# Third-layer expert output Y spread over four PSUM banks in the looped chunks, with looser bank-reuse waits on TensorE

A Trainium2 kernel in raw Bass, reviewed for correctness before it was run.

## The reference

~~~python
import numpy as np
import jax
import jax.numpy as jnp
def _softmax(x, axis=-1):
    return jax.nn.softmax(x, axis=axis)
def _gelu(x):
    return jax.nn.gelu(x, approximate=True)
def _silu(x):
    return jax.nn.silu(x)
def _sigmoid(x):
    return jax.nn.sigmoid(x)
def _layernorm(x, axis=-1, eps=1e-05):
    m = jnp.mean(x, axis=axis, keepdims=True)
    v = jnp.var(x, axis=axis, keepdims=True)
    return (x - m) / jnp.sqrt(v + eps)
def _scatter_add(tgt, idx, src, axis=0):
    return tgt.at[idx].add(src)
def _segment_sum(src, seg, n):
    return jax.ops.segment_sum(src, seg, n)
kernel_name = 'mk_seq_preln_d1_jaxref_r8_a54337'
def setup_inputs(seed: int=0):
    np.random.seed(seed)
    _w = jnp.asarray
    def _L0_attn_setup():
        import jax, jax.numpy as jnp
        import numpy as np
        DEPTH = 2
        DIM = 128
        SDIM = 32
        B = 32
        S = 64
        EPS = 1e-05
        def _run_selective_scan(x, Wd, bd, Wi, bi, A_log, Wo, bo):
            delta = jax.nn.softplus(jnp.einsum('bsd,dn->bsn', x, Wd) + bd)
            u = jnp.einsum('bsd,dn->bsn', x, Wi) + bi
            decay = jnp.exp(-delta * jax.nn.softplus(A_log))
            drive = delta * u
            def step(h, t):
                d, g = t
                h = d * h + g
                return (h, h)
            h0 = jnp.zeros((x.shape[0], Wd.shape[1]), x.dtype)
            final, hs = jax.lax.scan(step, h0, (decay.swapaxes(0, 1), drive.swapaxes(0, 1)))
            hs = hs.swapaxes(0, 1)
            y = jnp.einsum('bsn,nd->bsd', hs, Wo) + bo
            return (y, final)
        def _reference_tuple_inner(shot_embeddings, Wd, bd, Wi, bi, A_log, Wo, bo, Ws, bs, gamma, beta):
            hidden = shot_embeddings
            class_state = None
            for l in range(Wd.shape[0]):
                hidden, state = _run_selective_scan(hidden, Wd[l], bd[l], Wi[l], bi[l], A_log[l], Wo[l], bo[l])
                class_state = jnp.einsum('bn,nd->bd', state, Ws[l]) + bs[l]
                hidden = hidden + class_state[:, None, :]
            pooled = class_state + hidden.mean(axis=1)
            mu = pooled.mean(axis=-1, keepdims=True)
            var = pooled.var(axis=-1, keepdims=True)
            class_repr = (pooled - mu) / jnp.sqrt(var + EPS) * gamma + beta
            return (class_repr, hidden)
        key = jax.random.key(seed)
        ks = jax.random.split(key, 10)
        sc = 0.02
        return {'shot_embeddings': jax.random.normal(ks[0], (B, S, DIM), jnp.float32), 'Wd': jax.random.normal(ks[1], (DEPTH, DIM, SDIM), jnp.float32) * sc, 'bd': jnp.zeros((DEPTH, SDIM), jnp.float32), 'Wi': jax.random.normal(ks[2], (DEPTH, DIM, SDIM), jnp.float32) * sc, 'bi': jnp.zeros((DEPTH, SDIM), jnp.float32), 'A_log': jax.random.normal(ks[3], (DEPTH, SDIM), jnp.float32), 'Wo': jax.random.normal(ks[4], (DEPTH, SDIM, DIM), jnp.float32) * sc, 'bo': jnp.zeros((DEPTH, DIM), jnp.float32), 'Ws': jax.random.normal(ks[5], (DEPTH, SDIM, DIM), jnp.float32) * sc, 'bs': jnp.zeros((DEPTH, DIM), jnp.float32), 'gamma': jnp.ones((DIM,), jnp.float32), 'beta': jnp.zeros((DIM,), jnp.float32)}
    _L0_attn_in = _L0_attn_setup()
    def _L0_ffn_setup():
        import jax, jax.numpy as jnp
        import numpy as np
        B, S, D, O, E, K = (2, 256, 128, 128, 8, 2)
        key = jax.random.key(seed)
        ks = jax.random.split(key, 6)
        def w(k, shape, fan_in):
            return jax.random.normal(k, shape, jnp.float32) * fan_in ** (-0.5)
        return {'x': jax.random.normal(ks[0], (B, S, D), jnp.float32), 'gate_w': w(ks[1], (E, D), D), 'gate_b': jnp.zeros((E,), jnp.float32), 'w1': w(ks[2], (E, D, O), D), 'b1': jnp.zeros((E, O), jnp.float32), 'w2': w(ks[3], (E, O, O), O), 'b2': jnp.zeros((E, O), jnp.float32), 'w3': w(ks[4], (E, O, O), O), 'b3': jnp.zeros((E, O), jnp.float32)}
    _L0_ffn_in = _L0_ffn_setup()
    _d = {'L0_attn_shot_embeddings': _L0_attn_in['shot_embeddings'], 'L0_attn_Wd': _L0_attn_in['Wd'], 'L0_attn_bd': _L0_attn_in['bd'], 'L0_attn_Wi': _L0_attn_in['Wi'], 'L0_attn_bi': _L0_attn_in['bi'], 'L0_attn_A_log': _L0_attn_in['A_log'], 'L0_attn_Wo': _L0_attn_in['Wo'], 'L0_attn_bo': _L0_attn_in['bo'], 'L0_attn_Ws': _L0_attn_in['Ws'], 'L0_attn_bs': _L0_attn_in['bs'], 'L0_attn_gamma': _L0_attn_in['gamma'], 'L0_attn_beta': _L0_attn_in['beta'], 'L0_ffn_gate_w': _L0_ffn_in['gate_w'], 'L0_ffn_gate_b': _L0_ffn_in['gate_b'], 'L0_ffn_w1': _L0_ffn_in['w1'], 'L0_ffn_b1': _L0_ffn_in['b1'], 'L0_ffn_w2': _L0_ffn_in['w2'], 'L0_ffn_b2': _L0_ffn_in['b2'], 'L0_ffn_w3': _L0_ffn_in['w3'], 'L0_ffn_b3': _L0_ffn_in['b3']}
    _x0 = _d['L0_attn_shot_embeddings']
    _d['L0_attn_shot_embeddings'] = jax.random.normal(jax.random.fold_in(jax.random.key(seed), 1), (4, 512, 128), dtype=_x0.dtype)
    del _x0
    return _d
def reference(L0_attn_shot_embeddings, L0_attn_Wd, L0_attn_bd, L0_attn_Wi, L0_attn_bi, L0_attn_A_log, L0_attn_Wo, L0_attn_bo, L0_attn_Ws, L0_attn_bs, L0_attn_gamma, L0_attn_beta, L0_ffn_gate_w, L0_ffn_gate_b, L0_ffn_w1, L0_ffn_b1, L0_ffn_w2, L0_ffn_b2, L0_ffn_w3, L0_ffn_b3):
    def _L0_attn_ref(shot_embeddings, Wd, bd, Wi, bi, A_log, Wo, bo, Ws, bs, gamma, beta):
        import jax, jax.numpy as jnp
        import numpy as np
        DEPTH = 2
        DIM = 128
        SDIM = 32
        B = 32
        S = 64
        EPS = 1e-05
        def _run_selective_scan(x, Wd, bd, Wi, bi, A_log, Wo, bo):
            delta = jax.nn.softplus(jnp.einsum('bsd,dn->bsn', x, Wd) + bd)
            u = jnp.einsum('bsd,dn->bsn', x, Wi) + bi
            decay = jnp.exp(-delta * jax.nn.softplus(A_log))
            drive = delta * u
            def step(h, t):
                d, g = t
                h = d * h + g
                return (h, h)
            h0 = jnp.zeros((x.shape[0], Wd.shape[1]), x.dtype)
            final, hs = jax.lax.scan(step, h0, (decay.swapaxes(0, 1), drive.swapaxes(0, 1)))
            hs = hs.swapaxes(0, 1)
            y = jnp.einsum('bsn,nd->bsd', hs, Wo) + bo
            return (y, final)
        def _reference_tuple_inner(shot_embeddings, Wd, bd, Wi, bi, A_log, Wo, bo, Ws, bs, gamma, beta):
            hidden = shot_embeddings
            class_state = None
            for l in range(Wd.shape[0]):
                hidden, state = _run_selective_scan(hidden, Wd[l], bd[l], Wi[l], bi[l], A_log[l], Wo[l], bo[l])
                class_state = jnp.einsum('bn,nd->bd', state, Ws[l]) + bs[l]
                hidden = hidden + class_state[:, None, :]
            pooled = class_state + hidden.mean(axis=1)
            mu = pooled.mean(axis=-1, keepdims=True)
            var = pooled.var(axis=-1, keepdims=True)
            class_repr = (pooled - mu) / jnp.sqrt(var + EPS) * gamma + beta
            return (class_repr, hidden)
        return _reference_tuple_inner(shot_embeddings, Wd, bd, Wi, bi, A_log, Wo, bo, Ws, bs, gamma, beta)[1]
    def _L0_ffn_ref(x, gate_w, gate_b, w1, b1, w2, b2, w3, b3):
        import jax, jax.numpy as jnp
        import numpy as np
        B, S, D, O, E, K = (2, 256, 128, 128, 8, 2)
        probs = jax.nn.softmax(x @ gate_w.T + gate_b, axis=-1)
        _, topi = jax.lax.top_k(probs, K)
        onehot = jax.nn.one_hot(topi, E, dtype=probs.dtype)
        cw = jnp.einsum('bske,bsk->bse', onehot, probs[..., :K])
        out = jnp.zeros(x.shape[:2] + (O,), x.dtype)
        for e in range(E):
            h = jax.nn.relu(x @ w1[e] + b1[e])
            h = jax.nn.relu(h @ w2[e] + b2[e])
            h = h @ w3[e] + b3[e]
            out = out + cw[..., e:e + 1] * h
        return out
    x = L0_attn_shot_embeddings
    x = x + _L0_attn_ref(_layernorm(x, axis=-1), L0_attn_Wd, L0_attn_bd, L0_attn_Wi, L0_attn_bi, L0_attn_A_log, L0_attn_Wo, L0_attn_bo, L0_attn_Ws, L0_attn_bs, L0_attn_gamma, L0_attn_beta)
    x = x + _L0_ffn_ref(_layernorm(x, axis=-1), L0_ffn_gate_w, L0_ffn_gate_b, L0_ffn_w1, L0_ffn_b1, L0_ffn_w2, L0_ffn_b2, L0_ffn_w3, L0_ffn_b3)
    return x
_drawn_inputs = setup_inputs
def setup_inputs(seed=0):
    import zlib
    import numpy as np
    out = dict(_drawn_inputs(seed))
    spreads = {'L0_attn_bd': (0.0, 2.0),
     'L0_attn_bi': (0.0, 0.1),
     'L0_attn_bo': (0.0, 0.1),
     'L0_attn_bs': (0.0, 0.1),
     'L0_attn_gamma': (1.0, 0.2),
     'L0_attn_beta': (0.0, 0.1),
     'L0_ffn_gate_b': (0.0, 0.1),
     'L0_ffn_b1': (0.0, 0.744),
     'L0_ffn_b2': (0.0, 0.517),
     'L0_ffn_b3': (0.0, 0.353)}
    factors = {'L0_attn_Wd': 30.323}
    for name, (base, spread) in spreads.items():
        noise = np.random.default_rng([zlib.crc32(name.encode()), seed]).standard_normal(out[name].shape)
        drawn = base * np.exp(spread * noise) if base else spread * noise
        out[name] = jnp.asarray(drawn.astype(out[name].dtype))
    for name, factor in factors.items():
        out[name] = (out[name] * factor).astype(out[name].dtype)
    return out
~~~

## The kernel before

This version passed the check below.

Parts that the change does not touch are left out, as marked.

~~~python
from contextlib import ExitStack
import concourse.bass as bass
from concourse import mybir
F32 = mybir.dt.float32
F16 = mybir.dt.float16
ALU = mybir.AluOpType
ACT = mybir.ActivationFunctionType
AX = mybir.AxisListType
P = 128
B, S, D = 4, 512, 128
N = 32
L = 2
E = 8
J = S // P
ITEMS = J * E
EPS = 1e-5
WARM = (9, 0, 8)
AHEAD = 2
LAG2, LAG3 = 2, 4
DEPTH = 4
NORM_ACT, NORM_POOL, NORM_VECTOR = ((0,), (0, 1)), ((3,), (2, 3)), (1, 2)
GROUPS = ((0, 1), (1, J))
POOL_L2 = [(0, 2, 4, 6, 7), (0, 1, 2, 4, 6), (0, 2, 4, 6)]
GSTEPS = 18
CAP = 20.0
FAR = -1e30
R_BO, R_BS, R_BD, R_BI, R_A = 0, L, 2 * L, 3 * L, 4 * L
ROWS_SCAN = 5 * L
R_B1, R_B2, R_GW = ROWS_SCAN, ROWS_SCAN + E, ROWS_SCAN + 2 * E
ROWS_FFN = 3 * E
ROWS = ROWS_SCAN + ROWS_FFN
def program(nc, x_in, Wd, bd, Wi, bi, A_log, Wo, bo, Ws, bs, gate_w, gate_b, w1, b1, w2, b2, w3, b3, out):
    with ExitStack() as ctx:
        def sb(name, shape, dt=F32):
            return ctx.enter_context(nc.sbuf_tensor(name, shape, dt))
        def sem(name):
            return ctx.enter_context(nc.semaphore(name))
        bank = [ctx.enter_context(nc.psum_tensor(f"bank{i}", [P, 512], F32)) for i in range(8)]
        ZD, ZI = bank[0], bank[1]
        Z2H = [bank[0:2], [bank[7], bank[2]]]
        XT = bank[2:6]
        RB = bank[2]
        PROJ = [*bank[3:6], bank[2]]
        IDLE = bank[5]
        MISC = bank[6]
        WCEN, COMP = bank[7], bank[7]
        TR2 = [bank[7], bank[6], bank[6], bank[7]]
        GATE, CWT, B3P = bank[7], bank[7], [bank[6], bank[6], bank[7], bank[6]]
        Z1, Z2, Y = bank[0:2], bank[3:5], [bank[5], bank[2]]
        ident = sb("ident", [P, P])
        centre = sb("centre", [P, P])
        of_batch = sb("of_batch", [P, B])
        of_tile = sb("of_tile", [B * E, B])
        eps = sb("eps", [P, 1])
        first = sb("first", [P, E])
        rows = sb("rows", [ROWS_SCAN, P])
        rows_ffn = sb("rows_ffn", [ROWS_FFN, P])
        cols = sb("cols", [P, ROWS])
        wdi = sb("wdi", [P, L, 2, N])
        wcen = sb("wcen", [P, 2, N])
        wos0 = sb("wos0", [2 * N, D])
        wosT = sb("wosT", [P, 2, B, N])
        wdi1 = sb("wdi1", [P, 2, B, N])
        bobs = sb("bobs", [P, 2, D])
        bsum1 = sb("bsum1", [P, D])
        bsum0 = sb("bsum0", [P, 1])
        comp = sb("comp", [P, 2, 2, P])
        wos1 = sb("wos1", [P, 2, D])
        wo1 = sb("wo1", [P, B, D])
        ws1 = sb("ws1", [P, B, D])
        const2 = sb("const2", [P, 2])
        bias2 = sb("bias2", [P, 2])
        spa = sb("spa", [P, 4, L])
        nspa = sb("nspa", [P, L])
        gw16 = sb("gw16", [P, 2, E], F16)
        gb = sb("gb", [P, E])
        b3r = sb("b3r", [B * E, D])
        b3d = sb("b3d", [B * E, B, D])
        b3h = sb("b3h", [B * E, B, D], F16)
        b3l = sb("b3l", [B * E, B, D], F16)
        xt = sb("xt", [P, J, B, D])
        stats = sb("stats", [P, B, J, 6])
        var = sb("var", [P, 4, B, J])
        lnv1 = sb("lnv1", [P, B, J])
        rstd1 = sb("rstd1", [P, B, J])
        rexp = sb("rexp", [P, J, B, N])
        rb = sb("rb", [P, S])
        xT = sb("xT", [P, B, S])
        stats2 = sb("stats2", [P, J, B, 6])
        mv = sb("mv", [P, J, B, 2])
        lnv = sb("lnv", [P, J, B])
        rstd = sb("rstd", [P, J, B])
        nmr = sb("nmr", [P, J, B])
        xn = sb("xn", [P, 2, B, D])
        zd = sb("zd", [P, S])
        zi = sb("zi", [P, S])
        lowz = sb("lowz", [P, S])
        expz = sb("expz", [P, S])
        logz = sb("logz", [P, S])
        delta = sb("delta", [P, S])
        decay = sb("decay", [P, S])
# ... lines 102 to 115 left out
        T = J * B
# ... lines 117 to 127 left out
        pr = sb("pr", [P, T, 2])
        cw = sb("cw", [P, T, E])
        cwTh = sb("cwTh", [B * E, J, P], F16)
        cwTl = sb("cwTl", [B * E, J, P], F16)
# ... lines 132 to 141 left out
        a_low, a_act, a_done = sem("a_low"), sem("a_act"), sem("a_done")
        zd_mm, zi_mm, zd_done, zi_done, z_low, z_exp, z_log, z_delta, z_decay, z_drive, scanned = (
            sem(n) for n in ("zd_mm", "zi_mm", "zd_done", "zi_done", "z_low", "z_exp", "z_log", "z_delta", "z_decay",
                             "z_drive", "scanned"))
        bsum_done, const_done, bias_mm, bias_done = (sem(n) for n in ("bsum_done", "const_done", "bias_mm", "bias_done"))
        biased, last_done, proj_mm = sem("biased"), sem("last_done"), sem("proj_mm")
        ln_stat, ln_log, ln_rstd, ln_nmr, norm_act, norm_pool, norm_vector, ln_tr, ln_hi, ln_lo = (
            sem(n) for n in ("ln_stat", "ln_log", "ln_rstd", "ln_nmr", "norm_act", "norm_pool", "norm_vector", "ln_tr", "ln_hi", "ln_lo"))
        gate_mm, gate_step, gate_exp, cwT_mm, cwT_done, b3_mm, b3_added = (
            sem(n) for n in ("gate_mm", "gate_step", "gate_exp", "cwT_mm", "cwT_done", "b3_mm", "b3_added"))
        wh_done, wl_done = sem("wh_done"), sem("wl_done")
        dve = sem("dve")
        z1_mm, z2_mm, y_mm = sem("z1_mm"), sem("z2_mm"), sem("y_mm")
        r1_done, h1_done, l1_done, r2_done, h2_done = (
            sem(n) for n in ("r1_done", "h1_done", "l1_done", "r2_done", "h2_done"))
        l2_pool, l2_dve, y_used = sem("l2_pool"), sem("l2_dve"), sem("y_used")
        b3_split, half_done, stored = sem("b3_split"), sem("half_done"), sem("stored")
        block = ctx.enter_context(nc.Block())
        def at(item, plus=1):
            c, k = item
            return c * E + (k + plus)
        def back(c, k, lag):
            return (c, k - lag) if k >= lag else (c - 1, k - lag + E)
        def real(item):
            c, k = item
            return not isinstance(c, int) or 0 <= c * E + k < ITEMS
        def wait(eng, s, value):
            if not isinstance(value, int) or value > 0:
                eng.wait_ge(s, value)
        def l2_on_pool(c):
            return POOL_L2[c] if isinstance(c, int) and c < AHEAD else POOL_L2[AHEAD]
        def wait_l2(eng, item, plus=1):
            c, k = item[0], item[1] + plus - 1
            if k < 0:
                c, k = c - 1, k + E
            if isinstance(c, int) and c < 0:
                return
            mine, usual = l2_on_pool(c), len(POOL_L2[AHEAD])
            earlier = POOL_L2[:c] if isinstance(c, int) and c < AHEAD else POOL_L2[:AHEAD]
            more = sum(len(e) - usual for e in earlier)
            on_pool = sum(e <= k for e in mine)
            wait(eng, l2_pool, c * usual + (more + on_pool))
            wait(eng, l2_dve, c * (E - usual) + (k + 1 - on_pool - more))
        def over_items(eng, step, lag):
            for c in range(AHEAD):
                for k in range(E):
                    step(c, k)
            with eng.Fori(AHEAD, J) as c:
                for k in range(E):
                    step(c, k)
            for k in range(lag):
                step(J, k)
        def place(c, k):
            return c * E + k if isinstance(c, int) and c < AHEAD else None
        HALVES = [slice(0, S // 2), slice(S // 2, S)]
        def by_batch(psum):
            return psum[:, :].rearrange("p (b d) -> p b d", b=B)
        @block.sync
        def _(sp):
            for b in range(B):
                sp.dma_start(xt[:, :, b, :], x_in[b].rearrange("(j p) d -> p j d", p=P)).then_inc(x_here[b], 16)
            for r, v in ((R_BD, bd), (R_BI, bi), (R_A, A_log)):
                sp.dma_start(rows[r:r + L, :].rearrange("l (b n) -> l b n", b=B),
                             v.unsqueeze(1).to_broadcast([L, B, N])).then_inc(rows_here, 16)
            for r, v in ((R_BO, bo), (R_BS, bs)):
                sp.dma_start(rows[r:r + L, :], v).then_inc(rows_here, 16)
            for i, w in enumerate((w1, w2, w3)):
                sp.dma_start(wf[:, i, :, :], w.rearrange("e d o -> d e o")).then_inc(w_here[i], 16)
            for c in range(J - 1):
                sp.wait_ge(y_used, (c + 1) * E)
                sp.dma_start(out[:, c * P:(c + 1) * P, :].rearrange("b p d -> p b d"), xt[:, c, :, :]).then_inc(stored, 16)
            for n, (s, value) in enumerate(((half_done, 1), (y_used, ITEMS))):
                sp.wait_ge(s, value)
                half = slice(n * B // 2, (n + 1) * B // 2)
                sp.dma_start(out[half, S - P:S, :].rearrange("b p d -> p b d"), xt[:, J - 1, half, :]).then_inc(stored, 16)
            sp.wait_ge(stored, 16 * (J - 1 + 2))
        @block.gpsimd
        def _(pool):
            pool.memset(ident[:, :], 0.0).then_inc(ident_done, 1)
            pool.wait_ge(ident_done, 1)
            pool.affine_select(out=ident[:, :], in_=ident[:, :], compare_op=ALU.not_equal, fill=1.0, base=0,
                               pattern=[[-1, P]], channel_multiplier=1).then_inc(ident_done, 1)
            for w, v in enumerate((Wo, Ws)):
                pool.dma_start(wos1[:, w, :], v[1].partition_broadcast(B)).then_inc(wos1_here, 16)
            for i, v in enumerate((bo, bs)):
                pool.dma_start(bobs[:, i, :], v[1].partition_broadcast(P)).then_inc(bohalfhere, 16)
            for r, v in ((R_B1, b1), (R_B2, b2), (R_GW, gate_w)):
                pool.dma_start(rows_ffn[r - ROWS_SCAN:r - ROWS_SCAN + E, :], v).then_inc(ffn_rows_here, 16)
            pool.dma_start(b3r[:, :], b3.partition_broadcast(B)).then_inc(b3_here, 16)
            pool.dma_start(gb[:, :], gate_b.partition_broadcast(P)).then_inc(gb_here, 16)
            pool.wait_ge(masks_done, 2)
            pool.wait_ge(wos1_here, 32)
            for w, to in enumerate((wo1, ws1)):
                pool.tensor_tensor(to[:, :, :], wos1[:, w, :].unsqueeze(1).to_broadcast([P, B, D]),
                                   of_batch[:, :].unsqueeze(2).to_broadcast([P, B, D]), ALU.mult).then_inc(blocks_done, 1)
            pool.wait_ge(b3_here, 16)
            pool.wait_ge(blocks_done, 2)
            pool.tensor_tensor(b3d[:, :, :], b3r[:, :].unsqueeze(1).to_broadcast([B * E, B, D]),
                               of_tile[:, :].unsqueeze(2).to_broadcast([B * E, B, D]), ALU.mult).then_inc(blocks_done, 1)
            pool.wait_ge(bohalfhere, 32)
            pool.tensor_tensor(bsum1[:, :], bobs[:, 0, :], bobs[:, 1, :], ALU.add).then_inc(biased, 1)
            pool.wait_ge(biased, 1)
            pool.wait_ge(xT_mm, B)
            pool.wait_ge(var_done, 1)
            for j in range(J):
                pool.tensor_tensor(xt[:, j, :, :], xt[:, j, :, :], bsum1[:, :].unsqueeze(1).to_broadcast([P, B, D]), ALU.add).then_inc(biased, 1)
            def low_weights(i):
                pool.wait_ge(wh_done, i + 1)
# ... lines 250 to 252 left out
            def normalise(j):
# ... lines 254 to 256 left out
                for t in NORM_POOL[min(j, 1)]:
                    done = pool.tensor_scalar(xn[:, j % 2, t, :], xt[:, j, t, :], rstd[:, j, t:t + 1], nmr[:, j, t:t + 1],
                                              ALU.mult, ALU.add)
                done.then_inc(norm_pool, 1)
            normalise(0)
            low_weights(2)
            normalise(1)
            def step(c, k):
# ... lines 265 to 267 left out
                if real(item):
                    pool.wait_ge(r1_done, at(item))
                    pool.wait_ge(h1_done, at(item))
                    wait(pool, z2_mm, at(item, 1 - DEPTH))
                    pool.tensor_tensor(l1[:, k % DEPTH, :], r1[:, k % DEPTH, :], h1[:, k % DEPTH, :], ALU.subtract).then_inc(l1_done, 1)
                if place(c, k) == 3:
                    normalise(2)
                item = back(c, k, LAG2)
                if real(item) and item[1] in l2_on_pool(item[0]):
                    q = item[1] % DEPTH
                    pool.wait_ge(h2_done, at(item))
                    wait(pool, y_mm, at(item, 1 - DEPTH))
                    pool.tensor_tensor(l2[:, q, :], r2[:, q, :], h2[:, q, :], ALU.subtract).then_inc(l2_pool, 1)
            over_items(pool, step, LAG2)
        @block.scalar
        def _(act):
# ... lines 284 to 355 left out
            def step(c, k):
                item = (c, k)
                if real(item):
                    act.wait_ge(z1_mm, at(item))
                    wait(act, l1_done, at(item, 1 - DEPTH))
                    bias = cols[:, R_B1 + k:R_B1 + k + 1]
                    act.activation(r1[:, k % DEPTH, :], Z1[k % 2][:, :], ACT.Relu, bias=bias).then_inc(r1_done, 1)
                    wait(act, z2_mm, at(item, 1 - DEPTH))
                    act.activation(h1[:, k % DEPTH, :], Z1[k % 2][:, :], ACT.Relu, bias=bias).then_inc(h1_done, 1)
                item = back(c, k, LAG2)
                if real(item):
                    e = item[1]
                    act.wait_ge(z2_mm, at(item))
                    wait_l2(act, item, 1 - DEPTH)
                    act.activation(r2[:, e % DEPTH, :], Z2[e % 2][:, :], ACT.Relu, bias=cols[:, R_B2 + e:R_B2 + e + 1]).then_inc(r2_done, 1)
                for work, j in meanwhile.get(place(c, k), []):
                    work(j)
            over_items(act, step, LAG2)
        @block.vector
        def _(v):
# ... lines 376 to 384 left out
            v.wait_ge(ident_done, 2)
            v.tensor_scalar(centre[:, :], ident[:, :], -1.0 / D, None, ALU.add).then_inc(centre_done, 1)
            v.tensor_reduce(of_batch[:, :], ident[:, :].rearrange("p (b n) -> p b n", b=B), AX.X, ALU.add).then_inc(masks_done, 1)
            v.tensor_reduce(of_tile[:, :], ident[0:B * E, 0:B * E].rearrange("p (t e) -> p t e", t=B), AX.X, ALU.add).then_inc(masks_done, 1)
            for b in range(B):
                v.wait_ge(x_here[b], 16)
# ... lines 391 to 395 left out
            then(done)
            v.tensor_tensor(var[:, 0, :, :], stats[:, :, :, 2], stats[:, :, :, 5], ALU.add).then_inc(var_done, 1)
            v.tensor_tensor(var[:, 1, :, :], stats[:, :, :, 1], stats[:, :, :, 4], ALU.subtract).then_inc(var_done, 1)
            v.wait_ge(var_done, 2)
            v.tensor_tensor(var[:, 2, :, :], var[:, 1, :, :], var[:, 1, :, :], ALU.mult).then_inc(var_done, 1)
            v.wait_ge(var_done, 3)
            v.scalar_tensor_tensor(var[:, 3, :, :], var[:, 2, :, :], D / 4.0, var[:, 0, :, :], ALU.mult, ALU.add).then_inc(var_done, 1)
            v.tensor_copy(wdi1[:, :, :, :], wdi[:, 1, :, :].unsqueeze(2).to_broadcast([P, 2, B, N]))
            v.wait_ge(wosT_mm, 1)
# ... lines 405 to 407 left out
            for l in range(L):
                if l == 0:
                    v.wait_ge(zd_mm, 1)
                    for i, h in enumerate(HALVES):
                        v.wait_ge(rb_done, i + 1)
                        v.tensor_tensor(zd[:, h], ZD[:, h], rb[:, h], ALU.mult).then_inc(zd_done, 1)
                    v.wait_ge(rowsT_mm, 1)
                    v.tensor_copy(cols[:, 0:ROWS_SCAN], MISC[:, 0:ROWS_SCAN]).then_inc(cols_done, 1)
                    zs, bias_d, bias_i = [(zd[:, h], zi[:, h]) for h in HALVES], cols[:, R_BD:R_BD + 1], cols[:, R_BI:R_BI + 1]
                    v.wait_ge(cols_done, 1)
                else:
                    zs, bias_d, bias_i = [(Z2H[i][0][:, h], Z2H[i][1][:, h]) for i, h in enumerate(HALVES)], bias2[:, 0:1], bias2[:, 1:2]
                    v.wait_ge(bias_done, 1)
                for i, h in enumerate(HALVES):
                    if l == 0:
                        v.wait_ge(zd_done, i + 1)
                    else:
                        v.wait_ge(zd_mm, i + 2)
                    v.tensor_scalar(lowz[:, h], zs[i][0], bias_d, CAP, ALU.add, ALU.min).then_inc(z_low, 1)
                if l == 0:
                    v.tensor_scalar(spa[:, 0, :], cols[:, R_A:R_A + L], CAP, None, ALU.min).then_inc(a_low, 1)
                    v.tensor_tensor(bsum0[:, :], cols[:, R_BO:R_BO + 1], cols[:, R_BS:R_BS + 1], ALU.add).then_inc(bsum_done, 1)
                    v.wait_ge(zi_mm, 1)
                    v.tensor_tensor(zi[:, :], ZI[:, :], rb[:, :], ALU.mult).then_inc(zi_done, 1)
                    v.wait_ge(a_act, 2)
                    then(v.tensor_tensor(spa[:, 3, :], cols[:, R_A:R_A + L], spa[:, 2, :], ALU.max))
                    v.tensor_scalar(nspa[:, :], spa[:, 3, :], -1.0, None, ALU.mult).then_inc(a_done, 1)
                    v.wait_ge(comp_mm, 2)
                    v.tensor_tensor(const2[:, :], MISC[:, 128:130], cols[:, R_BD + 1:R_BI + 2:L], ALU.add).then_inc(const_done, 1)
                    v.wait_ge(zi_done, 1)
                def scan(i):
# ... lines 439 to 443 left out
                    v.tensor_tensor_scan(hs[:, l, h], decay[:, h], drive[:, h],
                                         0.0 if i == 0 else hs[:, l, h.start - 1:h.start], ALU.mult, ALU.add).then_inc(scanned, 1)
                for i, h in enumerate(HALVES):
                    v.wait_ge(z_log, 2 * l + i + 1)
                    v.scalar_tensor_tensor(delta[:, h], zs[i][0], bias_d, logz[:, h], ALU.add, ALU.max).then_inc(z_delta, 1)
                    if i == 1:
                        scan(0)
                    if l == 0:
                        v.wait_ge(zi_done, 1)
                    else:
                        v.wait_ge(zi_mm, i + 2)
                    v.wait_ge(z_delta, 2 * l + i + 1)
                    v.scalar_tensor_tensor(drive[:, h], zs[i][1], bias_i, delta[:, h], ALU.add, ALU.mult).then_inc(z_drive, 1)
                if l == 1:
                    v.wait_ge(ffn_rowsT_mm, 1)
                    v.tensor_copy(cols[:, ROWS_SCAN:ROWS], MISC[:, 0:ROWS_FFN]).then_inc(ffn_cols_done, 1)
                scan(1)
                if l == 0:
                    v.wait_ge(const_done, 1)
                    v.wait_ge(bias_mm, 2)
                    v.tensor_tensor(bias2[:, :], MISC[:, 132:134], const2[:, :], ALU.add).then_inc(bias_done, 1)
            v.wait_ge(scanned, 2 * L)
            v.tensor_copy(last[:, :], hs[:, 1, S - 1:S].to_broadcast([P, P])).then_inc(last_done, 1)
# ... lines 467 to 471 left out
            def add_proj(j):
                v.wait_ge(biased, j + 2)
                v.wait_ge(proj_mm, j + 1)
                then(v.tensor_tensor(xt[:, j, :, :], xt[:, j, :, :], by_batch(PROJ[j]), ALU.add))
            def low(j):
                v.wait_ge(ln_hi, j + 1)
# ... lines 478 to 500 left out
            def shift(j):
                v.wait_ge(ln_rstd, j + 1)
                v.wait_ge(ln_stat, j + 1)
                v.scalar_tensor_tensor(nmr[:, j, :], mv[:, j, :, 0], -1.0, rstd[:, j, :], ALU.mult, ALU.mult).then_inc(ln_nmr, 1)
            def gate_steps(h, which):
                return [lambda n=n: gate(h, n) for n in which]
            def gate(h, *which):
                tiles = slice(B * GROUPS[h][0], B * GROUPS[h][1])
                count = tiles.stop - tiles.start
                wide = [P, count, E]
                def over_e(t):
                    return t[:, tiles].unsqueeze(2).to_broadcast(wide)
                firsts = first[:, :].unsqueeze(1).to_broadcast(wide)
                for n in which:
                    if n == 0:
                        v.wait_ge(gate_mm, h + 1)
                        done = v.tensor_tensor(lg[:, tiles, :], GATE[:, 0:count * E].rearrange("p (t e) -> p t e", e=E),
                                               gb[:, :].unsqueeze(1).to_broadcast(wide), ALU.add)
                        done.then_inc(gate_step, 1)
                        continue
# ... lines 521 to 525 left out
                    elif n == 3:
                        done = v.scalar_tensor_tensor(sc[:, tiles, :], dl[:, tiles, :], 0.0, firsts, ALU.is_equal, ALU.mult)
                    elif n in (4, 10):
                        done = v.tensor_reduce(ms[:, tiles], sc[:, tiles, :], AX.X, ALU.max)
                    elif n == 5:
                        done = v.tensor_tensor(top1[:, tiles, :], sc[:, tiles, :], over_e(ms), ALU.is_equal)
                    elif n == 6:
                        done = v.scalar_tensor_tensor(lg[:, tiles, :], top1[:, tiles, :], FAR, dl[:, tiles, :], ALU.mult, ALU.add)
                    elif n == 7:
                        done = v.tensor_reduce(m2[:, tiles], lg[:, tiles, :], AX.X, ALU.max)
                    elif n == 8:
                        done = v.tensor_tensor(eq[:, tiles, :], lg[:, tiles, :], over_e(m2), ALU.is_equal)
                    elif n == 9:
                        done = v.tensor_tensor(sc[:, tiles, :], eq[:, tiles, :], firsts, ALU.mult)
                    elif n == 11:
                        done = v.tensor_tensor(top2[:, tiles, :], sc[:, tiles, :], over_e(ms), ALU.is_equal)
                    elif n == 12:
                        v.wait_ge(gate_exp, h + 1)
                        done = v.tensor_reduce(den[:, tiles], ex[:, tiles, :], AX.X, ALU.add)
                    elif n == 13:
                        done = v.reciprocal(den[:, tiles], den[:, tiles])
                    elif n == 14:
                        done = v.tensor_tensor(pr[:, tiles, :], ex[:, tiles, 0:2], den[:, tiles].unsqueeze(2).to_broadcast([P, count, 2]), ALU.mult)
                    elif n == 15:
                        done = v.tensor_tensor(top1[:, tiles, :], top1[:, tiles, :], pr[:, tiles, 0:1].to_broadcast(wide), ALU.mult)
                    elif n == 16:
                        done = v.tensor_tensor(top2[:, tiles, :], top2[:, tiles, :], pr[:, tiles, 1:2].to_broadcast(wide), ALU.mult)
                    else:
                        done = v.tensor_tensor(cw[:, tiles, :], top1[:, tiles, :], top2[:, tiles, :], ALU.add)
                    done.then_inc(gate_step, 1)
            v.wait_ge(pool_const, 1)
# ... lines 557 to 560 left out
            for t in NORM_VECTOR:
                done = v.tensor_scalar(xn[:, 0, t, :], xt[:, 0, t, :], rstd[:, 0, t:t + 1], nmr[:, 0, t:t + 1], ALU.mult, ALU.add)
            done.then_inc(norm_vector, 1)
            add_proj(1)
            statistics(1, between=lambda: low(0))
            shift(1)
            v.wait_ge(gb_here, 16)
            weave([lambda: add_proj(2), lambda: add_proj(3)], gate_steps(0, range(0, 2)))
            statistics(2, gate_steps(0, range(2, 10)))
            gate(0, 10)
            def cwT_copy(h):
                v.wait_ge(cwT_mm, h + 1)
                chunks = slice(*GROUPS[h])
                cwT = CWT[0:B * E, chunks.start * P:chunks.stop * P].rearrange("p (j q) -> p j q", q=P)
                then(v.tensor_copy(cwTh[:, chunks, :], cwT))
                v.tensor_tensor(cwTl[:, chunks, :], cwT, cwTh[:, chunks, :], ALU.subtract).then_inc(cwT_done, 1)
            def add_b3(j):
                v.wait_ge(b3_mm, j + 1)
                if j < 2:
                    v.wait_ge(y_used, (6, 10)[j])
                v.tensor_tensor(xt[:, j, :, :], xt[:, j, :, :], by_batch(B3P[j]), ALU.add).then_inc(b3_added, 1)
            def before_sums(i):
                if i == 0:
                    statistics(3, gate_steps(0, range(11, GSTEPS)))
                    shift(2)
                if i == 1:
                    low(1)
            def after_sums(i):
                if i in (2, 10):
                    cwT_copy(i // 10)
                if i == 2:
                    shift(3)
                if i in (3, 4):
                    low(i - 1)
                if i in (7, 11, 12, 13):
                    add_b3({7: 0, 11: 1, 12: 2, 13: 3}[i])
            def step(c, k):
                i = place(c, k)
                item = (c, k)
                if real(item):
                    q = k % DEPTH
                    v.wait_ge(r2_done, at(item))
                    wait(v, y_mm, at(item, 1 - DEPTH))
                    v.tensor_copy(h2[:, q, :], r2[:, q, :]).then_inc(h2_done, 1)
                if i is not None:
                    before_sums(i)
                item = back(c, k, LAG3 - LAG2)
                if real(item):
                    chunk, e = item
                    v.wait_ge(y_mm, at(item))
                    wait(v, y_used, at(item, 0))
                    if i in (2, 10):
                        v.wait_ge(gate_step, GSTEPS * (i // 10 + 1))
                    if i in (8, 12, E * AHEAD - 1):
                        v.wait_ge(b3_added, {8: 1, 12: 2}.get(i, J))
                    def weigh(t):
                        y = xt[:, chunk, t, :]
                        done = v.scalar_tensor_tensor(y, Y[e % 2][:, t * D:(t + 1) * D], cw[:, chunk * B + t, e:e + 1], y, ALU.mult, ALU.add)
                        if t == B - 1:
                            done.then_inc(y_used, 1)
                        elif t == B // 2 - 1 and isinstance(chunk, int) and chunk * E + e == ITEMS - 1:
                            done.then_inc(half_done, 1)
                    small = gate_steps(1, range(5 * (i - 6), min(5 * (i - 5), GSTEPS))) if i in (6, 7, 8, 9) else []
                    weave([lambda t=t: weigh(t) for t in range(B)], small)
                if real((c, k)) and k not in l2_on_pool(c):
                    v.wait_ge(h2_done, at((c, k)))
                    v.tensor_tensor(l2[:, k % DEPTH, :], r2[:, k % DEPTH, :], h2[:, k % DEPTH, :], ALU.subtract).then_inc(l2_dve, 1)
                if i is not None:
                    after_sums(i)
            over_items(v, step, LAG3 - LAG2)
        @block.tensor
        def _(pe):
            def keep_warm(n):
                for _ in range(n):
                    pe.matmul(IDLE[:, 0:P], ident[:, :], ident[:, :], start=True, stop=True)
            pe.wait_ge(ident_done, 2)
            for b in range(B):
                pe.wait_ge(x_here[b], 16)
                for j in range(J):
                    done = pe.transpose(XT[b][:, j * P:(j + 1) * P], xt[:, j, b, :], ident[:, :])
                done.then_inc(xT_mm, 1)
                if b == 0:
                    pe.wait_ge(wdi_here, 32)
                    pe.wait_ge(centre_done, 1)
                    pe.matmul(WCEN[:, 0:2 * N], centre[:, :], wdi[:, 0, :, :], start=True, stop=True).then_inc(wcen_mm, 1)
            pe.wait_ge(wos_here, 32)
            pe.transpose(MISC[:, 64:64 + 2 * N], wos0[:, :], ident[0:2 * N, 0:2 * N]).then_inc(wosT_mm, 1)
            pe.wait_ge(wcen_done, 1)
            pe.wait_ge(xT_done, B)
            for kind, z, z_mm in ((0, ZD, zd_mm), (1, ZI, zi_mm)):
                for b in range(B):
                    done = pe.matmul(z[b * N:(b + 1) * N, :], wcen[:, kind, :], xT[:, b, :], start=True, stop=True)
                done.then_inc(z_mm, 1)
                if kind == 0:
                    pe.wait_ge(rexp_done, 1)
                    for j in range(J):
                        done = pe.transpose(RB[:, j * P:(j + 1) * P], rexp[:, j, :, :], ident[:, :])
                    done.then_inc(rb_mm, 1)
                    pe.wait_ge(wosT_done, 1)
                    pe.wait_ge(rows_here, 16 * 5)
                    pe.transpose(MISC[:, 0:ROWS_SCAN], rows[:, :], ident[0:ROWS_SCAN, 0:ROWS_SCAN]).then_inc(rowsT_mm, 1)
                    for w in range(2):
                        done = pe.matmul(COMP[:, w * 2 * P:(w + 1) * 2 * P], wosT[:, w, :, :], wdi1[:, :, :, :], start=True, stop=True)
                    done.then_inc(comp_mm, 1)
            pe.wait_ge(cols_done, 1)
            pe.wait_ge(bsum_done, 1)
            for kind in range(2):
                done = pe.matmul(MISC[:, 128 + kind:129 + kind], wdi1[:, kind, :, :], bsum0[:, :], start=True, stop=True)
            done.then_inc(comp_mm, 1)
            keep_warm(WARM[0])
# ... lines 671 to 724 left out
            def weights_transposed(h):
                pe.wait_ge(gate_step, GSTEPS * (h + 1))
                for j in range(*GROUPS[h]):
                    done = pe.transpose(CWT[0:B * E, j * P:(j + 1) * P], cw[:, j * B:(j + 1) * B, :], ident[:, :])
                done.then_inc(cwT_mm, 1)
            def b3_term(j):
                if j == 0:
                    pe.wait_ge(b3_split, 2)
                    pe.wait_ge(ln_lo, J)
                    pe.wait_ge(cwT_done, 1)
                else:
                    pe.wait_ge(cwT_done, 2)
                    pe.wait_ge(b3_added, {1: 1, 2: 1, 3: 2}[j])
                for n, (c, b) in enumerate(((cwTh, b3h), (cwTh, b3l), (cwTl, b3h))):
                    done = pe.matmul(B3P[j][:, :], c[:, j, :], b[:, :, :], start=n == 0, stop=n == 2)
                done.then_inc(b3_mm, 1)
            transposes(0)
            proj_hidden(J - 1)
            meanwhile = {0: [(proj_class, 3)], 1: [(transposes, 1)], 5: [(transposes, 2), (weights_transposed, 0)],
                         6: [(transposes, 3)], 8: [(gates, 1)], 9: [(b3_term, 0)], 13: [(weights_transposed, 1)],
                         14: [(b3_term, 1), (b3_term, 2)], 15: [(b3_term, 3)]}
            def step(c, k):
                item = (c, k)
                i = place(c, k)
                if real(item):
                    layernormed = c + 1 if i is not None else J
                    if i == 0:
                        pe.wait_ge(wl_done, 1)
                    if k == 0:
                        pe.wait_ge(ln_hi, layernormed)
                    wait(pe, h1_done, at(item, -1))
                    z = Z1[k % 2][:, :]
                    pe.matmul(z, wh[:, 0, k, :], xh[:, c, :], start=True, stop=False)
                    pe.matmul(z, wl[:, 0, k, :], xh[:, c, :], start=False, stop=False)
                    if k == 0:
                        pe.wait_ge(ln_lo, layernormed)
                    pe.matmul(z, wh[:, 0, k, :], xl[:, c, :], start=False, stop=True).then_inc(z1_mm, 1)
                if i == 0:
                    gates(0)
                item = back(c, k, LAG2)
                if real(item):
                    e, q = item[1], item[1] % DEPTH
                    if i == LAG2:
                        pe.wait_ge(wl_done, 2)
                    if i in (LAG2, LAG2 + 1):
                        pe.wait_ge(ln_stat, e + 1)
                    wait(pe, r2_done, at(item, -1))
                    pe.wait_ge(h1_done, at(item))
                    z = Z2[e % 2][:, :]
                    pe.matmul(z, wh[:, 1, e, :], h1[:, q, :], start=True, stop=False)
                    pe.matmul(z, wl[:, 1, e, :], h1[:, q, :], start=False, stop=False)
                    pe.wait_ge(l1_done, at(item))
                    pe.matmul(z, wh[:, 1, e, :], l1[:, q, :], start=False, stop=True).then_inc(z2_mm, 1)
                item = back(c, k, LAG3)
                if real(item):
                    e, q = item[1], item[1] % DEPTH
                    wait(pe, y_used, at(item, -1))
                    if i == LAG3:
                        pe.wait_ge(wl_done, 3)
                    if i in (LAG3, LAG3 + 1):
                        pe.wait_ge(ln_stat, e + 3)
                    pe.wait_ge(h2_done, at(item))
                    for n, (h, w) in enumerate(((h2, wh), (h2, wl), (l2, wh))):
                        if n == 2:
                            wait_l2(pe, item)
                        for t in range(B):
                            done = pe.matmul(Y[e % 2][:, t * D:(t + 1) * D], h[:, q, t * P:(t + 1) * P], w[:, 2, e, :],
                                             start=(n, t) == (0, 0), stop=(n, t) == (2, B - 1), skip_group_check=True)
                    done.then_inc(y_mm, 1)
                for work, j in meanwhile.get(i, []):
                    work(j)
            over_items(pe, step, LAG3)
_INS = ["L0_attn_shot_embeddings", "L0_attn_Wd", "L0_attn_bd", "L0_attn_Wi", "L0_attn_bi", "L0_attn_A_log", "L0_attn_Wo",
        "L0_attn_bo", "L0_attn_Ws", "L0_attn_bs", "L0_ffn_gate_w", "L0_ffn_gate_b", "L0_ffn_w1", "L0_ffn_b1", "L0_ffn_w2",
        "L0_ffn_b2", "L0_ffn_w3", "L0_ffn_b3"]
def kernel(**inputs):
    import numpy as _np
    import concourse.bacc as _bacc
    from concourse.bass_utils import run_bass_kernel_spmd as _run
    nc = _bacc.Bacc("TRN2", target_bir_lowering=False, num_devices=1)
    arrays, args = {}, []
    for name in _INS:
        a = _np.ascontiguousarray(inputs[name])
        arrays[f"in_{name}"] = a
        args.append(nc.dram_tensor(f"in_{name}", a.shape, mybir.dt.from_np(a.dtype), kind="ExternalInput").ap())
    args.append(nc.dram_tensor("result", [B, S, D], F32, kind="ExternalOutput").ap())
    program(nc, *args)
    r = _run(nc, [arrays], core_ids=[0])
    return r.results[0]["result"]
~~~

## The change

In the unrolled first two chunks the third expert matmul alternates between two PSUM banks, so TensorE must wait for the VectorE weighted sum of the item two back. Banks 6 and 7 are free once the layernorm transposes, gate products and b3 terms are finished. The change gives them to Y for everything issued in the rolled loop and the tail. As far as the `y_used` wait goes, TensorE can then run up to four items ahead of the weighted sums, with tighter waits kept on the items that first enter banks 6 and 7.

~~~diff
--- before.py
+++ after.py
@@ -45,9 +45,9 @@
         MISC = bank[6]
         WCEN, COMP = bank[7], bank[7]
         TR2 = [bank[7], bank[6], bank[6], bank[7]]
         GATE, CWT, B3P = bank[7], bank[7], [bank[6], bank[6], bank[7], bank[6]]
-        Z1, Z2, Y = bank[0:2], bank[3:5], [bank[5], bank[2]]
+        Z1, Z2, Y = bank[0:2], bank[3:5], [bank[5], bank[2], bank[6], bank[7]]
         ident = sb("ident", [P, P])
         centre = sb("centre", [P, P])
         of_batch = sb("of_batch", [P, B])
         of_tile = sb("of_tile", [B * E, B])
@@ -190,8 +190,10 @@
                 for k in range(E):
                     step(c, k)
             for k in range(lag):
                 step(J, k)
+        def y_banks(c):
+            return 2 if isinstance(c, int) and c < AHEAD else 4
         def place(c, k):
             return c * E + k if isinstance(c, int) and c < AHEAD else None
         HALVES = [slice(0, S // 2), slice(S // 2, S)]
         def by_batch(psum):
@@ -614,9 +616,9 @@
                     if i in (8, 12, E * AHEAD - 1):
                         v.wait_ge(b3_added, {8: 1, 12: 2}.get(i, J))
                     def weigh(t):
                         y = xt[:, chunk, t, :]
-                        done = v.scalar_tensor_tensor(y, Y[e % 2][:, t * D:(t + 1) * D], cw[:, chunk * B + t, e:e + 1], y, ALU.mult, ALU.add)
+                        done = v.scalar_tensor_tensor(y, Y[e % y_banks(chunk)][:, t * D:(t + 1) * D], cw[:, chunk * B + t, e:e + 1], y, ALU.mult, ALU.add)
                         if t == B - 1:
                             done.then_inc(y_used, 1)
                         elif t == B // 2 - 1 and isinstance(chunk, int) and chunk * E + e == ITEMS - 1:
                             done.then_inc(half_done, 1)
@@ -777,9 +779,9 @@
                     pe.matmul(z, wh[:, 1, e, :], l1[:, q, :], start=False, stop=True).then_inc(z2_mm, 1)
                 item = back(c, k, LAG3)
                 if real(item):
                     e, q = item[1], item[1] % DEPTH
-                    wait(pe, y_used, at(item, -1))
+                    wait(pe, y_used, at(item, -1 if y_banks(item[0]) == 2 else {6: -1, 7: -2}.get(e, -3)))
                     if i == LAG3:
                         pe.wait_ge(wl_done, 3)
                     if i in (LAG3, LAG3 + 1):
                         pe.wait_ge(ln_stat, e + 3)
@@ -787,9 +789,9 @@
                     for n, (h, w) in enumerate(((h2, wh), (h2, wl), (l2, wh))):
                         if n == 2:
                             wait_l2(pe, item)
                         for t in range(B):
-                            done = pe.matmul(Y[e % 2][:, t * D:(t + 1) * D], h[:, q, t * P:(t + 1) * P], w[:, 2, e, :],
+                            done = pe.matmul(Y[e % y_banks(item[0])][:, t * D:(t + 1) * D], h[:, q, t * P:(t + 1) * P], w[:, 2, e, :],
                                              start=(n, t) == (0, 0), stop=(n, t) == (2, B - 1), skip_group_check=True)
                     done.then_inc(y_mm, 1)
                 for work, j in meanwhile.get(i, []):
                     work(j)
~~~

## The check

The check is the build for the chip, then a run in the instruction-level simulator with its race detector on. The run must end, and the outputs must be finite and agree with the reference within bounds. The ways it can end:

A. it passes
B. a data race: two accesses to the same memory (SBUF, PSUM or DRAM) that nothing orders, a PSUM bank conflict among them
C. a semaphore race: a wait that different increments can meet, or an increment or clear that is not ordered with a wait and can change what the wait sees
D. deadlock or hang: instructions wait on each other for ever, whether the build finds the cycle, the simulator stops, or the run times out
E. NaN or inf turns up in an output or on the way
F. wrong values: finite, but they differ from the reference by more than the check allows
G. a read of memory that was never written or still holds another tile's data, or an access out of bounds
H. the build refuses the kernel: no space, an operand or instruction that the hardware rules do not allow, or a check of the builder such as low-precision accumulation
I. the chip stops the program with an error

## The review, before the run

Item number is n = c*8 + k. `at(item, p)` is n + p, and `y_used >= m` means items 0..m-1 have been weighed.

**Do both engines pick the same bank?** `y_banks` tests the Python type of the chunk.
- On TensorE with LAG3 = 4, items (1,4)..(1,7) are issued inside `Fori` as `(c-1, e)`. They therefore use four banks: 5, 2, 6, 7.
- VectorE lags by 2. It weighs (1,4) and (1,5) in unrolled code with `e % 2`, giving banks 5 and 2. It weighs (1,6) and (1,7) in the loop with `e % 4`, giving banks 6 and 7.
- These agree. In the tail the chunk is the int 3, which is not below AHEAD, so both sides use four banks.

**Banks 6 and 7 at first Y use.** The last other readers are `add_b3(3)` (bank 6, VectorE step 13) and `add_b3(2)` (bank 7, step 12).
- Item 14 waits 14-1 = 13 and item 15 waits 15-2 = 13.
- `y_used >= 13` means item 12 was weighed, in VectorE step 14, after both adds. This is safe.
- `cwT_copy(1)` runs at step 10, and the layernorm splits are covered by `ln_hi`/`ln_lo >= J` at item 16's z1. Both are safe.

**Steady state.**
- Item 16 (bank 5) waits 13, so item 12 is used. Item 18 (bank 6) waits 15, so item 14 is used. Item 20 waits 17.
- Items 22 and 23 wait longer than needed, which is harmless. No wait is stricter than before, so there is no new deadlock.

**Banks 5 and 2 at the change from two banks to four.** This is the place that deserves the least trust. Items 12 and 13 are emitted in the loop with offset -3, but the previous users of their banks ran under the two-bank rotation.
- Item 12 (1,4) writes bank 5. The previous owner is item 10 (1,2), because 2 % 2 = 0. It needs `y_used >= 11`. The new wait is 12-3 = 9; the old one was 11.
- Item 13 (1,5) writes bank 2. The previous owner is item 11. It needs 12. The new wait is 10.

Does anything else supply the order for item 12?
- `pe.wait_ge(h2_done, at(item))` needs h2 of item 12. VectorE makes it at the top of step 12, before it weighs item 10 in that same step.
- Item 11's own wait gives `y_used >= 10`. `b3_term(3)` waits `b3_added >= 2`, which `add_b3(1)` raises at step 11, after item 9 is weighed. Both stop one short of 11.
- The r2, h1 and l1 waits lead back to ScalarE and GpSimd. In the shown code those never wait on `y_used`.
- `wait_l2` guards only the third product group, after the `start` matmul has already written. For item 12 its VectorE count is 4, which is reached by l2 of item 11 in step 11.
- The visible code gives the per-engine `Fori` no barrier.

For item 13, h2 of 13 is the first operation of VectorE step 13, and weighing item 11 follows it. If TensorE is waiting on that h2, it can begin overwriting bank 2 just as VectorE starts reading it. So a TensorE write and a VectorE read of the same bank and partitions are unordered. The Trainium skill's PSUM page calls this a bank collision that the hardware does not arbitrate.

**Other checks.**
- `y_used` still gets one increment per item, so half-done and store counts are unchanged.
- h2 and l2 slots are guarded by `y_mm`, which is untouched.
- `start` falls only on the first matmul of each bank group and the other columns overwrite cleared bits, as before.
- Z1 (banks 0 and 1) and Z2 (banks 3 and 4) do not meet the four Y banks.
- Shapes, dtypes and PSUM space do not change.

The damage, if left to run, would be wrong sums for chunk 1, but the race detector should speak first.

Chances: A 8%, B 85%, C 1%, D 1%, E 0.5%, F 3%, G 0.5%, H 0.5%, I 0.5%.

Forecast: B

## The result

The version failed with a data race.

~~~text
PsumBankConflict: PSUM bank conflict (core 0): PE WRITE(bank5) and the earlier DVE READ(bank5) both use PSUM bank 5, partitions 0-31, and nothing orders them: the earlier instruction is DVE instruction #216 and engine PE is only synchronized with DVE instructions through #212. Two engines may not access one 2048-byte PSUM bank within the same 32-partition quadrant at the same time, reads included and whether or not their bytes overlap (here partitions 0-127 on DVE and 0-127 on PE): the bank is one single-ported RAM per partition and the hardware does not arbitrate. On trn2 the NEFF runs to completion and NRT reports TRAINIUM_NC_ERROR_TYPE_PSUM_COLLISION (NRT_EXEC_COMPLETED_WITH_ERR, code 1004), a colliding read can return corrupted data and a colliding Activation or DVE write is mostly dropped; measured for every pairing of a PE write, an Activation read or write and a DVE read or write in one block, clean across quadrants and across banks. Order the two with a semaphore wait, or put them on different banks. (neuron-cc's scheduler fences such pairs, in a pass concourse does not run; Tile serializes the accesses to each PSUM bank.)
Prior Instruction I-1063 : DVE TensorScalarPtr out=[dt.float32@xt_set+896:[[2048, 128], [1, 128]]] in=[dt.float32@bank5_set+384:[[512, 128], [1, 128]], dt.float32@cw_set+58:[[128, 128], [1, 1]], dt.float32@xt_set+896:[[2048, 128], [1, 128]]] op0=AluOpType.mult reverse0=False op1=AluOpType.add reverse1=False apply_transpose=False is_tensor_scalar_addr=False is_scalar_tensor_tensor=True is_tensor_tensor_scan=False negate_second_output=False  update:S[y_used]++1
Current Instruction I-2083 :  PE Matmult wait:S[h2_done]>=R[PE_tmp_2069] out=[dt.float32@bank5_set:[[512, 128], [1, 128]]] in=[dt.float16@wh_set+2560:[[3072, 128], [1, 128]], dt.float16@h2_set:[[2048, 128], [1, 128]]] start_tensor_calc=True stop_tensor_calc=False tile_size=(128, 128) tile_position=(0, 0) 
~~~

## The repair

A later version passed the same check. Against the failing version:

~~~diff
--- before.py
+++ after.py
@@ -8,19 +8,19 @@
 AX = mybir.AxisListType
 P = 128
 B, S, D = 4, 512, 128
 N = 32
 L = 2
 E = 8
 J = S // P
 ITEMS = J * E
 EPS = 1e-5
-WARM = (9, 0, 8)
+WARM = (9, 0, 6)
 AHEAD = 2
 LAG2, LAG3 = 2, 4
 DEPTH = 4
 NORM_ACT, NORM_POOL, NORM_VECTOR = ((0,), (0, 1)), ((3,), (2, 3)), (1, 2)
 GROUPS = ((0, 1), (1, J))
 POOL_L2 = [(0, 2, 4, 6, 7), (0, 1, 2, 4, 6), (0, 2, 4, 6)]
 GSTEPS = 18
 CAP = 20.0
 FAR = -1e30
@@ -40,19 +40,19 @@
         Z2H = [bank[0:2], [bank[7], bank[2]]]
         XT = bank[2:6]
         RB = bank[2]
         PROJ = [*bank[3:6], bank[2]]
         IDLE = bank[5]
         MISC = bank[6]
         WCEN, COMP = bank[7], bank[7]
         TR2 = [bank[7], bank[6], bank[6], bank[7]]
         GATE, CWT, B3P = bank[7], bank[7], [bank[6], bank[6], bank[7], bank[6]]
-        Z1, Z2, Y = bank[0:2], bank[3:5], [bank[5], bank[2], bank[6], bank[7]]
+        Z1, Z2, Y = bank[0:2], bank[3:5], [bank[5], bank[2]]
         ident = sb("ident", [P, P])
         centre = sb("centre", [P, P])
         of_batch = sb("of_batch", [P, B])
         of_tile = sb("of_tile", [B * E, B])
         eps = sb("eps", [P, 1])
         first = sb("first", [P, E])
         rows = sb("rows", [ROWS_SCAN, P])
         rows_ffn = sb("rows_ffn", [ROWS_FFN, P])
         cols = sb("cols", [P, ROWS])
@@ -185,20 +185,18 @@
         def over_items(eng, step, lag):
             for c in range(AHEAD):
                 for k in range(E):
                     step(c, k)
             with eng.Fori(AHEAD, J) as c:
                 for k in range(E):
                     step(c, k)
             for k in range(lag):
                 step(J, k)
-        def y_banks(c):
-            return 2 if isinstance(c, int) and c < AHEAD else 4
         def place(c, k):
             return c * E + k if isinstance(c, int) and c < AHEAD else None
         HALVES = [slice(0, S // 2), slice(S // 2, S)]
         def by_batch(psum):
             return psum[:, :].rearrange("p (b d) -> p b d", b=B)
         @block.sync
         def _(sp):
             for b in range(B):
                 sp.dma_start(xt[:, :, b, :], x_in[b].rearrange("(j p) d -> p j d", p=P)).then_inc(x_here[b], 16)
@@ -611,19 +609,19 @@
                     chunk, e = item
                     v.wait_ge(y_mm, at(item))
                     wait(v, y_used, at(item, 0))
                     if i in (2, 10):
                         v.wait_ge(gate_step, GSTEPS * (i // 10 + 1))
                     if i in (8, 12, E * AHEAD - 1):
                         v.wait_ge(b3_added, {8: 1, 12: 2}.get(i, J))
                     def weigh(t):
                         y = xt[:, chunk, t, :]
-                        done = v.scalar_tensor_tensor(y, Y[e % y_banks(chunk)][:, t * D:(t + 1) * D], cw[:, chunk * B + t, e:e + 1], y, ALU.mult, ALU.add)
+                        done = v.scalar_tensor_tensor(y, Y[e % 2][:, t * D:(t + 1) * D], cw[:, chunk * B + t, e:e + 1], y, ALU.mult, ALU.add)
                         if t == B - 1:
                             done.then_inc(y_used, 1)
                         elif t == B // 2 - 1 and isinstance(chunk, int) and chunk * E + e == ITEMS - 1:
                             done.then_inc(half_done, 1)
                     small = gate_steps(1, range(5 * (i - 6), min(5 * (i - 5), GSTEPS))) if i in (6, 7, 8, 9) else []
                     weave([lambda t=t: weigh(t) for t in range(B)], small)
                 if real((c, k)) and k not in l2_on_pool(c):
                     v.wait_ge(h2_done, at((c, k)))
                     v.tensor_tensor(l2[:, k % DEPTH, :], r2[:, k % DEPTH, :], h2[:, k % DEPTH, :], ALU.subtract).then_inc(l2_dve, 1)
@@ -774,29 +772,29 @@
                     pe.wait_ge(h1_done, at(item))
                     z = Z2[e % 2][:, :]
                     pe.matmul(z, wh[:, 1, e, :], h1[:, q, :], start=True, stop=False)
                     pe.matmul(z, wl[:, 1, e, :], h1[:, q, :], start=False, stop=False)
                     pe.wait_ge(l1_done, at(item))
                     pe.matmul(z, wh[:, 1, e, :], l1[:, q, :], start=False, stop=True).then_inc(z2_mm, 1)
                 item = back(c, k, LAG3)
                 if real(item):
                     e, q = item[1], item[1] % DEPTH
-                    wait(pe, y_used, at(item, -1 if y_banks(item[0]) == 2 else {6: -1, 7: -2}.get(e, -3)))
+                    wait(pe, y_used, at(item, -1))
                     if i == LAG3:
                         pe.wait_ge(wl_done, 3)
                     if i in (LAG3, LAG3 + 1):
                         pe.wait_ge(ln_stat, e + 3)
                     pe.wait_ge(h2_done, at(item))
                     for n, (h, w) in enumerate(((h2, wh), (h2, wl), (l2, wh))):
                         if n == 2:
                             wait_l2(pe, item)
                         for t in range(B):
-                            done = pe.matmul(Y[e % y_banks(item[0])][:, t * D:(t + 1) * D], h[:, q, t * P:(t + 1) * P], w[:, 2, e, :],
+                            done = pe.matmul(Y[e % 2][:, t * D:(t + 1) * D], h[:, q, t * P:(t + 1) * P], w[:, 2, e, :],
                                              start=(n, t) == (0, 0), stop=(n, t) == (2, B - 1), skip_group_check=True)
                     done.then_inc(y_mm, 1)
                 for work, j in meanwhile.get(i, []):
                     work(j)
             over_items(pe, step, LAG3)
 _INS = ["L0_attn_shot_embeddings", "L0_attn_Wd", "L0_attn_bd", "L0_attn_Wi", "L0_attn_bi", "L0_attn_A_log", "L0_attn_Wo",
         "L0_attn_bo", "L0_attn_Ws", "L0_attn_bs", "L0_ffn_gate_w", "L0_ffn_gate_b", "L0_ffn_w1", "L0_ffn_b1", "L0_ffn_w2",
         "L0_ffn_b2", "L0_ffn_w3", "L0_ffn_b3"]
 def kernel(**inputs):
~~~

## Which parts matter

Each of these was run through the same check:

- only the part of the repair at lines 17 to 17 (from `WARM = (9, 0, 8)`) of the failing version: failed with a data race, as before
- only the part of the repair at lines 49 to 49 (from `Z1, Z2, Y = bank[0:2], bank[3:5], [bank[5], bank[2], bank[6], bank[7]]`) of the failing version: was refused by the build ("IndexError: list index out of range /   line 626, in step: weave([lambda t=t: weigh(t) for t in range(B)], small) /   line 486, in weave: work()")
- only the part of the repair at lines 620 to 620 (from `done = v.scalar_tensor_tensor(y, Y[e % y_banks(chunk)][:, t * D:(t + 1`) of the failing version: failed with a data race, as before
- only the part of the repair at lines 783 to 783 (from `wait(pe, y_used, at(item, -1 if y_banks(item[0]) == 2 else {6: -1, 7: `) of the failing version: passed the check
- only the part of the repair at lines 793 to 793 (from `done = pe.matmul(Y[e % y_banks(item[0])][:, t * D:(t + 1) * D], h[:, q`) of the failing version: failed with a data race, as before

## Why

The fault is the looser wait on TensorE: `wait(pe, y_used, at(item, -1 if y_banks(item[0]) == 2 else {6: -1, 7: -2}.get(e, -3)))`. The offset -3 is right only when the previous user of the bank lies at least four items back. For items 12 and 13, the first under the new rotation, it lies two back.

Number items as n = c*8 + k. `y_used >= m` then means items 0 to m-1 have been weighed.

**The reader.** The tool's earlier instruction reads `bank5_set+384`, so t = 3. It uses `cw_set+58`, and 58 = 7*8 + 2, so chunk*4 + t = 7 and e = 2. That is chunk 1, e = 2, item 10. Chunk 1 is an unrolled chunk on VectorE at this point, so the bank is `Y[2 % 2]`, bank 5.

**The writer.** It takes `wh_set+2560`, and 2560 = 2*1024 + 4*128, so it is the third layer with e = 4. Its wait compares against a register, so it is in the loop. TensorE emits e = 4 there as `back(c, 0, 4)`, which is chunk c-1. On the first trip, c = 2, this is item 12, and `Y[4 % 4]` is bank 5 again. On the second trip it would be item 20, which waits for `y_used >= 17`, and that covers item 10. So the writer is item 12.

**The missing order.** Item 12 needs `y_used >= 11`. It waits for 12 - 3 = 9. Item 11, emitted in unrolled code, had already brought TensorE to `y_used >= 10`, still one short. The other wait of item 12's own before the write is `pe.wait_ge(h2_done, at(item))`. VectorE makes h2 of item 12 at the top of step 12 and then weighs item 10 in four instructions. The tool says TensorE is synchronised through #212 and the read is #216. That gap of four fits #212 being the h2 copy and #213 to #216 being the four `weigh` calls.

By the same arithmetic item 13 (e = 5, bank 2) follows item 11. It needs 12 and waits for 10. The run stopped earlier, so this second place is read from the code, not reported.

**The repair.** The change at line 783 alone, back to `wait(pe, y_used, at(item, -1))`, passed the check with the four banks still in place. It makes item 12 wait for 11 and item 13 for 12, exactly the weighing of the previous owners. This is a real order on the semaphore that the last `weigh` raises, so it cures the race and does not merely silence the report.

The rest of the repair goes back to two banks and is not needed for the check.
- The VectorE bank choice alone (line 620) and the TensorE bank choice alone (line 793) each still raced.
- The shorter `Y` list alone was refused with an `IndexError`, since `Y[e % y_banks(chunk)]` still indexes modulo four.
- `WARM` alone still raced; its one printed use, `keep_warm(WARM[0])`, sets a count of warm-up matmuls.
- Dropping `y_banks` alone was not run; once its callers are gone it is dead code.

With -1 everywhere TensorE is again held to two items ahead, so the wait that passed also gives up the purpose of the four banks. A narrower form would be `{4: -1, 5: -1, 6: -1, 7: -2}.get(e, -3)` (not run). It tightens e = 4 and 5 on both loop trips, because the loop body is emitted once, and in the tail.

The evidence does not settle whether the narrow form passes, nor what values the failing version would have produced.

## On a chip

It could do harm on a chip when TensorE is already waiting as h2 of item 12 is done: its matmul may then write bank 5 while VectorE reads it. The Trainium skill's PSUM page reports that the hardware does not arbitrate such a pair, that the run ends with status 1004 and that colliding reads mostly return wrong data; the `start` matmul and those after it, landing early, could also overwrite sums of item 10 not yet read. No chip run of this kernel is shown.

## The review in hindsight

The review named the fault and the letter. The deciding step was to ask who owned the bank last at the seam between the two rotations, and not only in the steady state: "The previous owner is item 10 (1,2), because 2 % 2 = 0. It needs `y_used >= 11`. The new wait is 12-3 = 9".

It then looked for anything else that could supply the order. It found that h2 of item 12 is made "at the top of step 12, before it weighs item 10 in that same step", and that item 11's own wait stops at 10. The tool's message fits both. It shows bank 5, the e = 2 read of chunk 1, a write whose printed wait is on `h2_done`, and a gap of four VectorE instructions.

Its second place, item 13 on bank 2, is sound by the same count, but the run stopped before it could be reported.

## What to carry to other kernels

When a buffer rotation changes length partway through a kernel, work out for each of the first items under the new length which earlier work last used its bank, and set the wait from that work and not from the new period. A loop body emitted once needs the strictest wait that any of its trips needs, the first trip after unrolled code included, unless a wait ahead of the loop already covers that trip. A wait on an earlier output of the reading engine orders at most what stands up to that output in the engine's stream: here `h2_done` was raised just before the reads that mattered.
